# A change to a kernel

A Trainium2 kernel in Tile for eight cores. Each change is traced through the code before it is run; then its result is given, and at the end why.

## The inputs

From the reference program:

~~~python
kernel_name = 'mk_prb_d2_jaxref_r8_1374e3'
~~~

The reference program's inputs, by name, type and shape, before any split over the cores:

~~~text
L0_attn_x: bfloat16 [32, 256, 128]
L0_attn_W_qkv: bfloat16 [128, 384]
L0_attn_W_out: bfloat16 [128, 128]
L0_ffn_router_w: bfloat16 [64, 128]
L0_ffn_e_bias: bfloat16 [64]
L0_ffn_Wg: bfloat16 [64, 128, 64]
L0_ffn_Wu: bfloat16 [64, 128, 64]
L0_ffn_Wd: bfloat16 [64, 64, 128]
L0_ffn_SWg: bfloat16 [128, 128]
L0_ffn_SWu: bfloat16 [128, 128]
L0_ffn_SWd: bfloat16 [128, 128]
L1_attn_Wq: bfloat16 [128, 128]
L1_attn_bq: bfloat16 [128]
L1_attn_Wk: bfloat16 [128, 128]
L1_attn_bk: bfloat16 [128]
L1_attn_Wv: bfloat16 [128, 128]
L1_attn_bv: bfloat16 [128]
L1_attn_Wm1: bfloat16 [256, 128]
L1_attn_bm1: bfloat16 [128]
L1_attn_Wm2: bfloat16 [128, 128]
L1_attn_bm2: bfloat16 [128]
L1_attn_Wo: bfloat16 [256, 128]
L1_attn_bo: bfloat16 [128]
L1_ffn_gate_w: bfloat16 [8, 128]
L1_ffn_w1: bfloat16 [8, 256, 128]
L1_ffn_w2: bfloat16 [8, 128, 256]
L1_ffn_w3: bfloat16 [8, 256, 128]
~~~

## The kernel

This version passes the check below.

~~~python
import numpy as np
import ml_dtypes
import concourse.bass as bass
import concourse.tile as tile
from concourse import mybir
BF = mybir.dt.bfloat16
HF = mybir.dt.float16
I32 = mybir.dt.int32
U16 = mybir.dt.uint16
F32 = mybir.dt.float32
ACT = mybir.ActivationFunctionType
ALU = mybir.AluOpType
AX = mybir.AxisListType
def input_shard_spec():
    eight = (("core_a", "core_b", "hbm"), None, None)
    return {"L0_attn_x": eight, "L0_ffn_Wg": eight, "L0_ffn_Wu": eight, "L0_ffn_Wd": eight,
            "L1_ffn_w1": eight, "L1_ffn_w2": eight, "L1_ffn_w3": eight}
def _constants():
    P = np.arange(128)
    ident = np.eye(128, dtype=np.float32)
    blk = (P[:, None] // 8 == P[None, :] // 8).astype(np.float32)
    M2 = np.arange(256)
    caus = np.concatenate([np.where(M2[None, :] > 2 * P[:, None] + a, -1e30, 0.0) for a in range(2)], 1).astype(np.float32)
    inv = (1.0 / 500000.0 ** (np.arange(0, 8, 2, dtype=np.float32) / 8)).astype(np.float32)
    t = np.arange(256, dtype=np.float32)
    fr = t[:, None] * inv[None, :]
    emb = np.concatenate([fr, fr], -1)
    cos, sin = np.cos(emb), np.sin(emb)
    sc = 8.0 ** -0.5
    order = np.concatenate([2 * P, 2 * P + 1])
    cosq = np.tile(cos[order].T, (16, 1)) * sc
    sinq = np.tile(sin[order].T, (16, 1)) * sc
    ctk = cos.reshape(128, 16)
    stk = sin.reshape(128, 16)
    blkc = (P[:, None] // 8 == np.arange(16)[None, :]).astype(np.float32)
    cat = np.concatenate([ident, blk, blkc, cosq, sinq, ctk, stk], 1).astype(np.float16)
    E = np.arange(64)
    same = (E[:, None] % 2 == E[None, :] % 2).astype(np.float32)
    lower = same * (E[None, :] < E[:, None])
    rows = E[None, :].repeat(64, 0)
    cols = np.stack([32.0 * E, 64.0 * (E // 2), E % 2], 1)
    sort = np.concatenate([same, lower, cols, rows], 1).astype(np.float16)
    return np.concatenate([ident, caus], 1).astype(ml_dtypes.bfloat16), cat, sort
def kernel(tc, ins, outs):
    nc = tc.nc
    V, S, G, T, SY = nc.vector, nc.scalar, nc.gpsimd, nc.tensor, nc.sync
    out = outs[0]
    cb_np, ch_np, cs_np = _constants()
    constb = nc.inline_tensor(cb_np, name="kconstb")
    consth = nc.inline_tensor(ch_np, name="kconsth")
    consts_ = nc.inline_tensor(cs_np, name="kconsts")
    NCONST = ch_np.shape[1]
    coef_dr = nc.dram_tensor("coef_dr", [2, 64, 512], HF)
    gate_dr = nc.dram_tensor("gate_dr", [8, 1024], HF)
    ET = mybir.EngineType
    MAIN = 20
    CH = 4
    with (
        tc.tile_pool(name="w", bufs=1) as wp,
        tc.tile_pool(name="a", bufs=1) as ap_,
        tc.tile_pool(name="r", bufs=2) as rp,
        tc.tile_pool(name="r4", bufs=6) as r4,
        tc.tile_pool(name="cbp", bufs=7) as cbp,
        tc.tile_pool(name="pmp", bufs=1) as pmp,
        tc.tile_pool(name="bp", bufs=3) as bp,
        tc.tile_pool(name="ps", bufs=6, space=bass.MemoryType.PSUM) as pp,
        tc.tile_pool(name="pa", bufs=1, space=bass.MemoryType.PSUM) as pa,
    ):
        cnt = [0]
        def ps(shape=(128, 512), dt=F32):
            cnt[0] += 1
            return pp.tile(list(shape), dt, tag="ps", name=f"ps{cnt[0]}")
        def st(pool, shape, dt=HF, name=None, tag=None):
            cnt[0] += 1
            kw = {"tag": tag} if tag else {}
            return pool.tile(list(shape), dt, name=name or f"t{cnt[0]}", **kw)
        S.preload_act_table_set("natural_log_exp_and_others")
        x_sb = st(wp, [128, 8, 128], BF, name="x_sb")
        xr = ins["L0_attn_x"][:, :, :].rearrange("b (p h) d -> p b (h d)", p=128)
        cbf = st(wp, [128, 640], BF, name="cbf")
        rw_sb = st(wp, [64, 128], BF, name="rw_sb")
        eb_sb = st(wp, [128, 64], BF, name="eb_sb")
        ebc = st(wp, [64, 1], BF, name="ebc")
        csr = st(wp, [64, cs_np.shape[1]], name="csr")
        wqkv = st(wp, [128, 384], BF, name="wqkv")
        cst = st(wp, [128, NCONST], name="cst")
        SY.dma_start(out=x_sb[:, 0:4, :].rearrange("p (b h) d -> p b (h d)", b=2), in_=xr[:, 0:2, :])
        S.dma_start(out=ebc[:], in_=ins["L0_ffn_e_bias"][:].unsqueeze(1))
        SY.dma_start(out=rw_sb[:], in_=ins["L0_ffn_router_w"][:, :])
        S.dma_start(out=cbf[:, 0:128], in_=constb[:, 0:128])
        SY.dma_start(out=eb_sb[:], in_=ins["L0_ffn_e_bias"][:].unsqueeze(0).to_broadcast([128, 64]))
        S.dma_start(out=csr[:], in_=consts_[:, :])
        SY.dma_start(out=x_sb[:, 4:8, :].rearrange("p (b h) d -> p b (h d)", b=2), in_=xr[:, 2:4, :])
        swg, swu, swd = (st(wp, [128, 128], BF, name=n) for n in ("swg", "swu", "swd"))
        wout = st(wp, [128, 128], BF, name="wout")
        wg, wu = (st(bp, [128, 64, 64], BF, tag="big", name=n) for n in ("wg", "wu"))
        wd = st(bp, [128, 32, 128], BF, tag="big", name="wd")
        wsh = [st(wp, [128, 512], BF, name=f"wsh{k}") for k in range(3)]
        bcol = st(wp, [128, 4], BF, name="bcol")
        bo_sb = st(wp, [1, 128], BF, name="bo_sb")
        gw_sb = st(wp, [8, 128], BF, name="gw_sb")
        sq = {}
        for n in ("Wq", "Wk", "Wv", "Wm2"):
            sq[n] = st(wp, [128, 128], BF, name=n)
        for n in ("Wm1", "Wo"):
            sq[n] = st(wp, [128, 2, 128], BF, name=n)
        def mid_loads():
            SY.dma_start(out=swg[:], in_=ins["L0_ffn_SWg"][:, :])
            SY.dma_start(out=swu[:], in_=ins["L0_ffn_SWu"][:, :])
            SY.dma_start(out=swd[:], in_=ins["L0_ffn_SWd"][:, :])
            SY.dma_start(out=wout[:], in_=ins["L0_attn_W_out"][:, :])
        def late_loads():
            SY.dma_start(out=cbf[:, 128:640], in_=constb[:, 128:640])
            SY.dma_start(out=gw_sb[:], in_=ins["L1_ffn_gate_w"][:, :])
            for n in ("Wq", "Wk", "Wv", "Wm2"):
                SY.dma_start(out=sq[n][:], in_=ins["L1_attn_" + n][:, :])
            for n in ("Wm1", "Wo"):
                SY.dma_start(out=sq[n][:], in_=ins["L1_attn_" + n][:, :].rearrange("(a p) d -> p a d", p=128))
            for j, n in enumerate(("bq", "bv", "bm1", "bm2")):
                SY.dma_start(out=bcol[:, j:j + 1], in_=ins["L1_attn_" + n][:].unsqueeze(1))
            SY.dma_start(out=bo_sb[:], in_=ins["L1_attn_bo"][:].unsqueeze(0))
        l1raw = st(wp, [128, 3, 256], BF, name="l1raw")
        l1sh = st(wp, [128, 768], BF, name="l1sh")
        l1w = st(wp, [128, 8, 768], BF, name="l1w")
        def l1_loads():
            for k, n in enumerate(("w1", "w3")):
                SY.dma_start(out=l1raw[:, k, :], in_=ins["L1_ffn_" + n][0, :, :].rearrange("(p a) d -> p (a d)", a=2))
            SY.dma_start(out=l1raw[:, 2, :], in_=ins["L1_ffn_w2"][0, :, :])
        def l1_transpose():
            p = ps((128, 6, 128), BF)
            for q in range(6):
                k, aa = q // 2, q % 2
                T.transpose(p[:, q, :], l1raw[:, k, 128 * aa:128 * aa + 128] if k < 2 else l1raw[:, 2, aa::2], ident)
            S.copy(l1sh[:], p[:].rearrange("p q f -> p (q f)"))
        def l1_gather():
            with tc.collective(replica_groups=[list(range(8))], shared_outs=[l1w[:]], sems=1) as cc:
                (recv,) = cc.sems
                cc.remote_dma_broadcast_einops(l1w[:], l1sh[:], remote_sem=recv, repeat="R p f -> S p R f")
                cc.wait_inc(recv, 16, acquire=[l1w[:]])
        def l1_w(e, k, aa):
            return l1w[:, e, 256 * k + 128 * aa:256 * k + 128 * aa + 128]
        ident = cbf[:, 0:128]
        caus = cbf[:, 128:640]
        idh = cst[:, 0:128]
        blkc = cst[:, 128:272]
        cosq = cst[:, 272:528]
        sinq = cst[:, 528:784]
        ctk = cst[:, 784:800].rearrange("p (a j) -> p a j", a=2)
        stk = cst[:, 800:816].rearrange("p (a j) -> p a j", a=2)
        same, lower = csr[:, 0:64], csr[:, 64:128]
        ecol, dcol, parc = csr[:, 128:129], csr[:, 129:130], csr[:, 130:131]
        iota64 = csr[:, 131:195]
        def load_shards():
            for k, n in enumerate(("Wg", "Wu")):
                SY.dma_start(out=wsh[k][:].rearrange("p (e i) -> p e i", e=8), in_=ins["L0_ffn_" + n][:, :, :].rearrange("e h i -> h e i"))
            SY.dma_start(out=wsh[2][:].rearrange("p (s h) -> p s h", s=4), in_=ins["L0_ffn_Wd"][:, :, :].rearrange("(s b) i h -> (b i) s h", b=2))
            SY.dma_start(out=cst[:], in_=consth[:, :])
            SY.dma_start(out=wqkv[:], in_=ins["L0_attn_W_qkv"][:, :])
        def gather_weights(k):
            full = (wg, wu, wd)[k][:].rearrange("p a b -> p (a b)").rearrange("p (r f) -> p r f", r=8)
            with tc.collective(replica_groups=[list(range(8))], shared_outs=[full], sems=1) as cc:
                (recv,) = cc.sems
                cc.remote_dma_broadcast_einops(full, wsh[k][:], remote_sem=recv, repeat="R p f -> S p R f")
                cc.wait_inc(recv, 16, acquire=[full])
        load_shards()
        for k in range(3):
            gather_weights(k)
        accs = [pa.tile([128, 4, 128], F32, name=f"acc{z}") for z in range(2)]
        zrow = st(wp, [1, 640], BF, name="zrow")
        G.memset(zrow[:], 0.0)
        ones1 = st(wp, [1, 128], name="ones1")
        G.memset(ones1[:], 1.0)
        onec = st(wp, [128, 1], name="onec")
        G.memset(onec[:], 1.0)
        epsc = st(wp, [128, 4], F32, name="epsc")
        G.memset(epsc[:, 2:3], -1e-6)
        G.memset(epsc[:, 3:4], 1e-6)
        G.memset(epsc[:, 0:1], 1e-5)
        G.memset(epsc[:, 1:2], -1.0)
        def accmm(i, lhsT, rhs):
            T.matmul(accs[i // 4][:, i % 4, :], lhsT, rhs, start=False, stop=True, skip_group_check=True)
        for hb in range(2):
            T.matmul(accs[hb][:], zrow[:, 512:640], zrow[:, 0:512], start=True, stop=True, skip_group_check=True)
        rst = st(ap_, [64, 6], F32, name="rst")
        rmv = st(ap_, [64, 2], F32, name="rmv")
        V.bn_stats(rst[:], rw_sb[:])
        V.bn_aggr(rmv[:], rst[:])
        rwh, rwl = st(ap_, [64, 128], BF, name="rwh"), st(ap_, [64, 128], BF, name="rwl")
        V.tensor_scalar(rwh[:], rw_sb[:], rmv[:, 0:1], None, ALU.subtract)
        V.scalar_tensor_tensor(rwl[:], rw_sb[:], rmv[:, 0:1], rwh[:], ALU.subtract, ALU.subtract)
        p = ps((128, 2, 64), BF)
        T.transpose(p[:, 0, :], rwh[:], ident[0:64, 0:64])
        T.transpose(p[:, 1, :], rwl[:], ident[0:64, 0:64])
        rwT = st(ap_, [128, 2, 64], BF, name="rwT")
        S.copy(rwT[:], p[:])
        stt = st(ap_, [128, 8, 6], F32, name="bst")
        mv = st(ap_, [128, 8, 2], F32, name="mv")
        rstd = st(ap_, [128, 8], F32, name="rstd")
        lnv = st(ap_, [128, 8], F32, name="lnv")
        nmr = st(ap_, [128, 8], F32, name="nmr")
        nrs = st(ap_, [128, 8], F32, name="nrs")
        xn = st(ap_, [128, 8, 128], name="xn")
        xT = st(ap_, [128, 8, 128], BF, name="xT")
        xnT = st(ap_, [128, 1024], name="xnT")
        for hb in range(2):
            i4 = slice(4 * hb, 4 * hb + 4)
            p = ps((128, 4, 128), BF)
            for i in range(4 * hb, 4 * hb + 4):
                T.transpose(p[:, i - 4 * hb, :], x_sb[:, i, :], ident)
            S.copy(xT[:, i4, :], p[:])
        plog = ps((128, 8, 64))
        def ln0a(hb):
            i4 = slice(4 * hb, 4 * hb + 4)
            R4 = range(4 * hb, 4 * hb + 4)
            for i in R4:
                V.bn_stats(stt[:, i, :], x_sb[:, i, :])
            for i in R4:
                V.bn_aggr(mv[:, i, :], stt[:, i:i + 1, :])
            S.activation(lnv[:, i4], mv[:, i4, 1], ACT.Ln, bias=epsc[:, 0:1])
            S.activation(rstd[:, i4], lnv[:, i4], ACT.Exp, scale=-0.5)
            V.tensor_scalar(nrs[:, i4], rstd[:, i4], -1.0, None, ALU.mult)
            for i in R4:
                for j in range(2):
                    T.matmul(plog[:, i, :], xT[:, i, :], rwT[:, j, :], start=(j == 0), stop=(j == 1))
        def ln0b(hb, act):
            i4 = slice(4 * hb, 4 * hb + 4)
            R4 = range(4 * hb, 4 * hb + 4)
            V.tensor_tensor(nmr[:, i4], nrs[:, i4], mv[:, i4, 0], ALU.mult)
            for i in R4:
                if i % 4 < act:
                    S.activation(xn[:, i, :], x_sb[:, i, :], ACT.Identity, bias=nmr[:, i:i + 1], scale=rstd[:, i:i + 1])
                else:
                    V.tensor_scalar(xn[:, i, :], x_sb[:, i, :], mv[:, i, 0:1], rstd[:, i:i + 1], ALU.subtract, ALU.mult)
            p = ps((128, 4, 128), HF)
            for i in R4:
                T.transpose(p[:, i - 4 * hb, :], xn[:, i, :], idh)
            S.copy(xnT[:, 512 * hb:512 * hb + 512], p[:].rearrange("p a b -> p (a b)"))
        perm = idx = rrow = None
        def rank_experts():
            nonlocal perm, idx, rrow
            ebf = st(wp, [64, 1], F32, name="ebf")
            V.tensor_copy(ebf[:], ebc[:])
            parf = st(wp, [64, 1], F32, name="parf")
            V.tensor_copy(parf[:], parc)
            rk = st(wp, [64, 2], F32, name="rk")
            tmpr = st(wp, [64, 2, 64], name="tmpr")
            V.scalar_tensor_tensor(tmpr[:, 0, :], eb_sb[0:64, :], ebf[:], same, ALU.is_gt, ALU.mult, accum_out=rk[:, 0:1])
            V.scalar_tensor_tensor(tmpr[:, 1, :], eb_sb[0:64, :], ebf[:], lower, ALU.is_equal, ALU.mult, accum_out=rk[:, 1:2])
            rank = st(wp, [64, 1], F32, name="rank")
            V.tensor_tensor(rank[:], rk[:, 0:1], rk[:, 1:2], ALU.add)
            slotv = st(wp, [64, 1], F32, name="slotv")
            V.scalar_tensor_tensor(slotv[:], rank[:], 2.0, parf[:], ALU.mult, ALU.add)
            rank1 = st(wp, [64, 1], name="rank1")
            V.tensor_scalar(rank1[:], rank[:], 1.0, None, ALU.add)
            perm = st(wp, [64, 64], name="perm")
            V.tensor_scalar(perm[:], iota64, slotv[:], None, ALU.is_equal)
            yield
            pg_ = st(wp, [64, 4, 8, 16], name="pg_")
            S.copy(pg_[:], perm[:].rearrange("p (c j) -> p c j", c=4).unsqueeze(2).to_broadcast([64, 4, 8, 16]))
            pd_ = st(wp, [64, 2, 2, 4, 16], name="pd_")
            for b in range(2):
                S.copy(pd_[:, :, b, :, :], perm[:].rearrange("p (k s b) -> p k s b", k=2, b=2)[:, :, :, b].unsqueeze(2).to_broadcast([64, 2, 4, 16]))
            pidx = ps((128, 6))
            for c in range(4):
                T.matmul(pidx[:, c:c + 1], pg_[:, c, :, :].rearrange("p g j -> p (g j)"), ecol, start=True, stop=True)
            for c in range(2):
                T.matmul(pidx[:, 4 + c:5 + c], pd_[:, c, :, :, :].rearrange("p b g j -> p (b g j)"), dcol, start=True, stop=True)
            prow = ps((1, 64))
            T.matmul(prow[:], rank1[:], idh[0:64, 0:64], start=True, stop=True)
            yield
            idx = st(wp, [128, 4, 2], U16, name="idx")
            V.tensor_copy(idx[:, 0:2, :].rearrange("p a b -> p (a b)"), pidx[:, 0:4])
            V.tensor_copy(idx[:, 2:4, 0], pidx[:, 4:6])
            V.tensor_scalar(idx[:, 2:4, 1], pidx[:, 4:6], 32.0, None, ALU.add)
            rrow = st(wp, [1, 64], F32, name="rrow")
            V.tensor_copy(rrow[:], prow[:])
            yield
        ws = [[None] * 2 for _ in range(3)]
        def sort_weights(k, q):
            raw = (wg, wu, wd)[k]
            t = st(wp, [128, 32, 64], BF, name=f"ws{k}{q}")
            ws[k][q] = t
            r_ = raw[:].bitcast(F32)
            if k == 2:
                r_ = r_.rearrange("p s (q d) -> p (s q) d", q=2)
            G.indirect_copy(t[:].bitcast(F32), r_, idx[:, (2 if k == 2 else 0) + q, :], True)
        def pair_w(s):
            q, j = s // 16, s % 16
            return (ws[0][q][:, 2 * j:2 * j + 2, :].rearrange("p a b -> p (a b)"),
                    ws[1][q][:, 2 * j:2 * j + 2, :].rearrange("p a b -> p (a b)"),
                    ws[2][q][:].rearrange("p (q s) d -> p s q d", q=2)[:, j, :, :])
        coefs, coefTs, kreg = [], [None, None], [None, None]
        def router(hb):
            i4 = slice(4 * hb, 4 * hb + 4)
            sc = st(rp, [128, 4, 64], F32, tag="sc")
            for j in range(4):
                S.activation(sc[:, j, :], plog[:, 4 * hb + j, :], ACT.Exp, scale=nrs[:, 4 * hb + j:4 * hb + j + 1])
            S.activation(sc[:], sc[:], ACT.Ln, bias=1.0)
            S.activation(sc[:], sc[:], ACT.Exp, scale=-1.0)
            yield
            sfc = st(rp, [128, 4, 64], F32, tag="sfc")
            V.tensor_tensor(sfc[:], sc[:], eb_sb[:].unsqueeze(1).to_broadcast([128, 4, 64]), ALU.add)
            yield
            sv = sfc[:].rearrange("p t (g k) -> p (t g) k", k=8)
            h4, l4 = st(rp, [128, 32, 4], F32, tag="h4"), st(rp, [128, 32, 4], F32, tag="l4")
            V.tensor_tensor(h4[:], sv[:, :, 0:4], sv[:, :, 4:8], ALU.max)
            yield
            V.tensor_tensor(l4[:], sv[:, :, 0:4], sv[:, :, 4:8], ALU.min)
            yield
            h2, l2 = st(rp, [128, 32, 2], F32, tag="rh2"), st(rp, [128, 32, 2], F32, tag="rl2")
            V.tensor_tensor(h2[:], h4[:, :, 0:2], h4[:, :, 2:4], ALU.min)
            yield
            V.tensor_tensor(l2[:], l4[:, :, 0:2], l4[:, :, 2:4], ALU.max)
            yield
            V.tensor_tensor(l2[:], l2[:], h2[:], ALU.max)
            yield
            V.tensor_tensor(h2[:], h4[:, :, 0:2], h4[:, :, 2:4], ALU.max)
            yield
            g1, g2 = st(rp, [128, 32], F32, tag="g1"), st(rp, [128, 32], F32, tag="g2")
            V.tensor_tensor(g1[:], h2[:, :, 0], h2[:, :, 1], ALU.min)
            yield
            V.tensor_tensor(g2[:], l2[:, :, 0], l2[:, :, 1], ALU.max)
            yield
            V.tensor_tensor(g2[:], g2[:], g1[:], ALU.max)
            yield
            V.tensor_tensor(g1[:], h2[:, :, 0], h2[:, :, 1], ALU.max)
            yield
            gs = st(rp, [128, 4, 8], F32, tag="gs")
            V.tensor_tensor(gs[:].rearrange("p t g -> p (t g)"), g1[:], g2[:], ALU.add)
            yield
            gm8 = st(rp, [128, 4, 8], F32, tag="gm8")
            for j in range(4):
                V.max(gm8[:, j, :], gs[:, j, :])
            yield
            gmask = st(rp, [128, 32], F32, tag="gmask")
            V.tensor_tensor(gmask[:].rearrange("p (t g) -> p t g", g=8), gs[:], gm8[:, :, 3:4].to_broadcast([128, 4, 8]), ALU.is_ge)
            yield
            V.tensor_tensor(sv, sv, gmask[:].unsqueeze(2).to_broadcast([128, 32, 8]), ALU.mult)
            yield
            em8 = st(rp, [128, 4, 8], F32, tag="em8")
            rep = st(rp, [128, 4, 64], F32, tag="rep")
            ssum = st(rp, [128, 4], F32, tag="ssum")
            for j in range(4):
                V.max(em8[:, j, :], sfc[:, j, :])
            yield
            for j in range(4):
                V.match_replace(rep[:, j, :], em8[:, j, :], sfc[:, j, :], -1e30)
            yield
            for j in range(4):
                V.scalar_tensor_tensor(sc[:, j, :], rep[:, j, :], -1e29, sc[:, j, :], ALU.is_le, ALU.mult, accum_out=ssum[:, j:j + 1])
            yield
            V.tensor_scalar(ssum[:], ssum[:], 1e-20, 0.4, ALU.add, ALU.mult)
            yield
            V.reciprocal(ssum[:], ssum[:])
            yield
            coef = st(rp, [128, 4, 64], tag="coef")
            V.tensor_tensor(coef[:], sc[:], ssum[:].unsqueeze(2).to_broadcast([128, 4, 64]), ALU.mult)
            yield
            p = ps((64, 4, 128), HF)
            for j in range(4):
                T.transpose(p[:, j, :], coef[:, j, :], idh)
            pk = ps((1, 64))
            for j in range(4):
                T.matmul(pk[:], onec[:], coef[:, j, :], start=(j == 0), stop=(j == 3))
            ct = st(ap_, [64, 512], name=f"coefT{hb}")
            S.copy(ct[:], p[:].rearrange("p a b -> p (a b)"))
            coefTs[hb] = ct
            kv_ = st(rp, [1, 64], F32, tag="kv_")
            V.scalar_tensor_tensor(kv_[:], pk[:], 0.0, rrow[:], ALU.is_gt, ALU.mult)
            km = st(rp, [1, 1], F32, tag="km")
            V.tensor_reduce(km[:], kv_[:], AX.X, ALU.max)
            ki = st(ap_, [1, 1], I32, name=f"ki{hb}")
            V.tensor_copy(ki[:], km[:])
            kreg[hb] = ki
            yield
        cbt = {}
        def cb_view(hb, s):
            return cbt[(hb, s // CH)][:, s % CH, :]
        def cb_load(eng, hb, c0, n, dst):
            for b in range(2):
                src = coef_dr[hb, :, :].rearrange("(s b) t -> b s t", b=2)[b, c0:c0 + n, :].unsqueeze(0).to_broadcast([64, n, 512])
                eng.dma_start(out=dst[64 * b:64 * b + 64, 0:n, :], in_=src)
        def coef_dma(hb):
            p = ps((64, 512))
            T.matmul(p[:], perm[:], coefTs[hb][:], start=True, stop=True)
            cs_ = st(ap_, [64, 512], name=f"coefS{hb}")
            S.copy(cs_[:], p[:])
            SY.dma_start(out=coef_dr[hb, :, :], in_=cs_[:])
        def cb_main(hb, lo, hi):
            for c in range(lo, hi):
                t = cbt[(hb, c)] = st(cbp, [128, CH, 512], tag="cb", name=f"cb{hb}{c}")
                cb_load(SY, hb, CH * c, CH, t)
        wrot = st(ap_, [128, 256], BF, name="wrot")
        a = wrot[:].rearrange("p (h j) -> p h j", j=8)
        bsrc = wqkv[:, 0:256].rearrange("p (h j) -> p h j", j=8)
        G.tensor_scalar(a[:, :, 0:4], bsrc[:, :, 4:8], -1.0, None, ALU.mult)
        G.tensor_copy(a[:, :, 4:8], bsrc[:, :, 0:4])
        kf = st(ap_, [128, 8, 128], name="kf")
        vo = st(ap_, [128, 8, 144], name="vo")
        G.memset(vo[:, :, 128:144], 1.0)
        qf = st(ap_, [128, 1024], name="qf")
        lastexp = [None]
        def feat(fo, u1, u2):
            x0 = st(rp, [128, 512], tag="rx0")
            V.tensor_tensor(x0[:], u1[:], u2[:], ALU.add)
            ex = st(rp, [128, 512], tag="rex")
            lastexp[0] = S.activation(ex[:], x0[:], ACT.Exp)
            x1 = st(rp, [128, 512], tag="rx1")
            V.tensor_scalar(x1[:], x0[:], 1.0, None, ALU.add)
            yield
            V.scalar_tensor_tensor(fo, ex[:], 1.0, x1[:], ALU.min, ALU.max)
        def attn0(hb):
            i4 = slice(4 * hb, 4 * hb + 4)
            pk, pkr, pv = ps((128, 4, 128)), ps((128, 4, 128)), ps((128, 4, 128))
            for j in range(4):
                i = 4 * hb + j
                lt = xnT[:, 128 * i:128 * i + 128]
                T.matmul(pk[:, j, :], lt, wqkv[:, 128:256], start=True, stop=True)
                T.matmul(pkr[:, j, :], lt, wrot[:, 128:256], start=True, stop=True)
                T.matmul(pv[:, j, :], lt, wqkv[:, 256:384], start=True, stop=True)
            S.copy(vo[:, i4, 0:128], pv[:])
            pq, pqr = ps(), ps()
            T.matmul(pq[:], wqkv[:, 0:128], xnT[:, 512 * hb:512 * hb + 512], start=True, stop=True)
            T.matmul(pqr[:], wrot[:, 0:128], xnT[:, 512 * hb:512 * hb + 512], start=True, stop=True)
            yield
            t1, t2 = st(rp, [128, 512], tag="rt1"), st(rp, [128, 512], tag="rt2")
            for tt, pz, tb in ((t1, pk, ctk), (t2, pkr, stk)):
                for b2 in range(2):
                    V.tensor_tensor(
                        tt[:, 256 * b2:256 * b2 + 256].rearrange("p (a h j) -> p a h j", a=2, j=8),
                        pz[:, 2 * b2:2 * b2 + 2, :].rearrange("p a (h j) -> p a h j", j=8),
                        tb.unsqueeze(2).to_broadcast([128, 2, 16, 8]), ALU.mult)
            yield
            fk = feat(kf[:, i4, :].rearrange("p a b -> p (a b)"), t1, t2)
            next(fk)
            t1, t2 = st(rp, [128, 512], tag="rt1"), st(rp, [128, 512], tag="rt2")
            for tt, pz, tb in ((t1, pq, cosq), (t2, pqr, sinq)):
                V.tensor_tensor(tt[:].rearrange("p (b t) -> p b t", b=2), pz[:].rearrange("p (b t) -> p b t", b=2),
                                tb.unsqueeze(1).to_broadcast([128, 2, 256]), ALU.mult)
            yield
            fq = feat(qf[:, 512 * hb:512 * hb + 512], t1, t2)
            next(fq)
            yield
            drain([fk])
            drain([fq])
        def attn0_tail(hb):
            pkv = ps((128, 2, 144))
            for b2 in range(2):
                for j in range(2):
                    i = 4 * hb + 2 * b2 + j
                    T.matmul(pkv[:, b2, :], kf[:, i, :], vo[:, i, :], start=(j == 0), stop=(j == 1))
            kvm = st(rp, [128, 2, 144], tag="kvm")
            V.tensor_tensor(kvm[:], pkv[:], blkc.unsqueeze(1).to_broadcast([128, 2, 144]), ALU.mult)
            yield
            yield
            pn, pd = ps((128, 4, 128)), ps((128, 4, 16))
            for j in range(4):
                qs = qf[:, 512 * hb + 128 * j:512 * hb + 128 * j + 128]
                T.matmul(pd[:, j, :], qs, kvm[:, j // 2, 128:144], start=True, stop=True)
            for j in range(4):
                qs = qf[:, 512 * hb + 128 * j:512 * hb + 128 * j + 128]
                T.matmul(pn[:, j, :], qs, kvm[:, j // 2, 0:128], start=True, stop=True)
            dm = st(rp, [128, 4, 16], F32, tag="dm")
            V.tensor_scalar(dm[:], pd[:], 1e-6, None, ALU.max)
            V.reciprocal(dm[:], dm[:])
            yield
            on = st(rp, [128, 4, 128], tag="on")
            V.tensor_tensor(on[:].rearrange("p a (h j) -> p a h j", j=8), pn[:].rearrange("p a (h j) -> p a h j", j=8),
                            dm[:].unsqueeze(3).to_broadcast([128, 4, 16, 8]), ALU.mult)
            yield
            yield
            p = ps((128, 4, 128), HF)
            for j in range(4):
                T.transpose(p[:, j, :], on[:, j, :], idh)
            onT = st(rp, [128, 4, 128], tag="onT")
            S.copy(onT[:], p[:])
            yield
            yield
            for j in range(4):
                accmm(4 * hb + j, onT[:, j, :], wout[:])
            yield
        mulc = [0]
        lastmm = [None]
        def mul_eng(frac):
            mulc[0] += frac
            if mulc[0] >= 1:
                mulc[0] -= 1
                return G
            return V
        class Unit:
            def __init__(self, w, rhs, base, cbv=None, frac=0.0, nat=False, pre=None):
                self.w, self.rhs, self.base, self.cbv, self.frac, self.nat, self.pre = w, rhs, base, cbv, frac, nat, pre
            def a1(self):
                if self.pre:
                    self.pre()
                lg, lu, self.wd = self.w()
                rg, ru = self.rhs()
                pg, pu = ps(), ps()
                T.matmul(pg[:], lg, rg, start=True, stop=True)
                lastmm[0] = T.matmul(pu[:], lu, ru, start=True, stop=True).ins
                sg = st(rp, [128, 512], tag="sg")
                S.activation(sg[:], pg[:], ACT.Silu)
                self.pu, self.sg = pu, sg
            def a2(self):
                self.h = st(r4, [128, 512], tag="h")
                V.tensor_tensor(self.h[:], self.pu[:], self.sg[:], ALU.mult)
            def a3(self):
                if self.cbv is not None:
                    h2_ = st(r4, [128, 512], tag="h2")
                    mul_eng(self.frac).tensor_tensor(h2_[:], self.h[:], self.cbv(), ALU.mult)
                    self.h = h2_
            def b(self):
                unit_b(self.h, self.wd, self.base, self.nat)
        def unit_b(h, wdn, base, nat=False):
            for j in range(4):
                c0 = 256 * (j // 2) + j % 2
                accmm(base + j, h[:, c0:256 * (j // 2) + 256:2] if nat else h[:, 128 * j:128 * j + 128], wdn)
        def xh(hb):
            return xnT[:, 512 * hb:512 * hb + 512]
        def shared0(hb):
            return Unit(lambda: (swg[:], swu[:], swd[:]), lambda: (xh(hb), xh(hb)), 4 * hb)
        def routed0(hb, s, cbv, frac):
            return Unit(lambda: pair_w(s), lambda: (xh(hb), xh(hb)), 4 * hb, cbv, frac)
        def step(fillers):
            while fillers:
                try:
                    if lastmm[0] is None:
                        next(fillers[0])
                    else:
                        with tc.issue_after(lastmm[0]):
                            next(fillers[0])
                    return
                except StopIteration:
                    fillers.pop(0)
        def drain(fillers):
            while fillers:
                step(fillers)
        def run_units(units, fillers=(), lag=4, rest=True):
            lists = [f if isinstance(f, list) else [f] for f in fillers]
            lastmm[0] = None
            for n in range(len(units) + lag):
                if n < len(units):
                    units[n].a1()
                if 0 <= n - 1 < len(units):
                    units[n - 1].a2()
                if 0 <= n - 2 < len(units):
                    units[n - 2].a3()
                if n >= lag:
                    units[n - lag].b()
                for f in lists:
                    step(f)
            if rest:
                for f in lists:
                    drain(f)
        def chunks(hb):
            n = kreg[hb]
            K = nc.values_load(n[0:1, 0:1], min_val=0, max_val=32, engines=[ET.PE, ET.Activation, ET.DVE, ET.Pool])
            def extra(c0):
                if c0 >= 32:
                    return
                with tc.If(K > c0):
                    cx = st(ap_, [128, CH, 512], name=f"cx{hb}{c0}", tag="cxr")
                    cb_load(G, hb, c0, CH, cx)
                    run_units([routed0(hb, s, (lambda s=s: cx[:, s - c0, :]), 0.4) for s in range(c0, c0 + CH)])
                    extra(c0 + CH)
            extra(MAIN)
        sqT = fold = bqk = bm1f = bh = bl = gwT = None
        def prep_small():
            nonlocal sqT, fold, bqk, bm1f, bh, bl, gwT
            p = ps((128, 4, 128), BF)
            for j, n in enumerate(("Wq", "Wk", "Wv", "Wm2")):
                T.transpose(p[:, j, :], sq[n][:], ident)
            yield
            sqT = st(wp, [128, 4, 128], BF, name="sqT")
            S.copy(sqT[:], p[:])
            p = ps((128, 4, 128))
            T.matmul(p[:, 0, :], sqT[:, 0, :], sqT[:, 1, :], start=True, stop=True)
            T.matmul(p[:, 1, :], sqT[:, 2, :], sq["Wo"][:, 1, :], start=True, stop=True)
            T.matmul(p[:, 2, :], sqT[:, 3, :], sq["Wo"][:, 0, :], start=True, stop=True)
            T.matmul(p[:, 3, 0:1], sqT[:, 1, :], bcol[:, 0:1], start=True, stop=True)
            yield
            fold = st(wp, [128, 3, 128], name="fold")
            S.copy(fold[:, 0:2, :], p[:, 0:2, :])
            S.mul(fold[:, 2, :], p[:, 2, :], 0.25)
            bqk = st(wp, [128, 1], F32, name="bqk")
            V.tensor_copy(bqk[:], p[:, 3, 0:1])
            bm1f = st(wp, [128, 1], F32, name="bm1f")
            V.tensor_copy(bm1f[:], bcol[:, 2:3])
            p = ps((1, 128))
            T.matmul(p[:], bcol[:, 3:4], sq["Wo"][:, 0, :], start=True, stop=False)
            T.matmul(p[:], bcol[:, 1:2], sq["Wo"][:, 1, :], start=False, stop=False)
            T.matmul(p[:], ones1[:, 0:1], bo_sb[:], start=False, stop=True)
            bh, bl = st(wp, [1, 128], name="bh"), st(wp, [1, 128], name="bl")
            V.tensor_copy(bh[:], p[:])
            V.tensor_tensor(bl[:], p[:], bh[:], ALU.subtract)
            p = ps((128, 8), BF)
            T.transpose(p[:], gw_sb[:], ident[0:8, 0:8])
            gwT = st(wp, [128, 8], BF, name="gwT")
            V.tensor_copy(gwT[:], p[:])
            yield
        x1T = st(ap_, [128, 4, 260], name="x1T")
        G.memset(x1T[:, :, 0:4], 0.0)
        xn1 = st(ap_, [128, 8, 128], name="xn1")
        magic = st(wp, [128, 4], I32, name="magic")
        G.memset(magic[:], 0x5F3759DF)
        def x1tile(i):
            return x1T[:, i // 2, 4 + i % 2:260:2]
        def x1half(hb, w=0):
            return x1T[:, 2 * hb:2 * hb + 2, 4 - w:260 - w]
        def ln1(hb):
            acc = accs[hb]
            st1 = st(rp, [128, 4, 6], F32, tag="st1")
            mv1 = st(rp, [128, 4, 2], F32, tag="mv1")
            for i in range(4):
                V.bn_stats(st1[:, i, :], acc[:, i, :])
            yield
            for i in range(4):
                V.bn_aggr(mv1[:, i, :], st1[:, i:i + 1, :])
            ve = st(rp, [128, 4], F32, tag="ve")
            V.tensor_scalar(ve[:], mv1[:, :, 1], 1e-5, None, ALU.add)
            ti = st(rp, [128, 4], I32, tag="ti")
            V.tensor_scalar(ti[:], ve[:].bitcast(I32), 1, None, ALU.logical_shift_right)
            y0 = st(rp, [128, 4], I32, tag="y0")
            V.tensor_tensor(y0[:], magic[:], ti[:], ALU.subtract)
            yy = y0[:].bitcast(F32)
            for _ in range(2):
                a = st(rp, [128, 4], F32, tag="nra")
                V.tensor_tensor(a[:], yy, yy, ALU.mult)
                V.scalar_tensor_tensor(a[:], a[:], -0.5, ve[:], ALU.mult, ALU.mult)
                yield
                y1 = st(rp, [128, 4], F32, tag="nry")
                V.scalar_tensor_tensor(y1[:], a[:], 1.5, yy, ALU.add, ALU.mult)
                yy = y1[:]
            rs1 = yy
            nb1 = st(rp, [128, 4], F32, tag="nb1")
            V.scalar_tensor_tensor(nb1[:], mv1[:, :, 0], -1.0, rs1, ALU.mult, ALU.mult)
            yield
            for i in range(4):
                if i % 2:
                    S.activation(xn1[:, 4 * hb + i, :], acc[:, i, :], ACT.Identity, bias=nb1[:, i:i + 1], scale=rs1[:, i:i + 1])
                else:
                    V.tensor_scalar(xn1[:, 4 * hb + i, :], acc[:, i, :], mv1[:, i, 0:1], rs1[:, i:i + 1], ALU.subtract, ALU.mult)
            yield
            yield
            p = ps((128, 4, 128), HF)
            for j in range(4):
                T.transpose(p[:, j, :], xn1[:, 4 * hb + j, :], idh)
            S.copy(x1T[:, 2 * hb:2 * hb + 2, 4:260].rearrange("p b (c t) -> p b t c", t=2), p[:].rearrange("p (b t) c -> p b t c", b=2))
        gbs = [None, None]
        def gate(hb):
            pgt = ps((128, 4, 8))
            for i in range(4):
                T.matmul(pgt[:, i, :], x1tile(4 * hb + i), gwT[:], start=True, stop=True)
            yield
            lg = st(rp, [128, 4, 8], F32, tag="lg")
            V.tensor_copy(lg[:], pgt[:])
            gm = st(rp, [128, 4, 8], F32, tag="gm")
            for i in range(4):
                V.max(gm[:, i, :], lg[:, i, :])
            th = st(rp, [128, 4], F32, tag="th")
            V.tensor_tensor(th[:], gm[:, :, 1], gm[:, :, 0], ALU.subtract)
            yield
            S.activation(th[:], th[:], ACT.Tanh, scale=0.5)
            yield
            w2_ = st(rp, [128, 4], F32, tag="w2_")
            V.tensor_scalar(w2_[:], th[:], 0.5, 0.5, ALU.mult, ALU.add)
            c1 = st(rp, [128, 4, 8], F32, tag="c1")
            c2 = st(rp, [128, 4, 8], F32, tag="c2")
            V.tensor_tensor(c1[:], lg[:], gm[:, :, 0:1].to_broadcast([128, 4, 8]), ALU.is_ge)
            V.tensor_tensor(c1[:], c1[:], th[:].unsqueeze(2).to_broadcast([128, 4, 8]), ALU.mult)
            V.tensor_tensor(c2[:], lg[:], gm[:, :, 1:2].to_broadcast([128, 4, 8]), ALU.is_ge)
            V.tensor_tensor(c2[:], c2[:], w2_[:].unsqueeze(2).to_broadcast([128, 4, 8]), ALU.mult)
            gwt = st(rp, [128, 4, 8], tag="gwt")
            V.tensor_tensor(gwt[:], c2[:], c1[:], ALU.subtract)
            yield
            yield
            p = ps((8, 4, 128), HF)
            for i in range(4):
                T.transpose(p[:, i, :], gwt[:, i, :], idh)
            yield
            gT = st(rp, [8, 512], tag="gT")
            V.tensor_copy(gT[:].rearrange("p (b c t) -> p b t c", b=2, t=2), p[:].rearrange("p (b t) c -> p b t c", b=2))
            gbs[hb] = st(bp, [128, 8, 512], tag="big", name=f"gb{hb}")
            SY.dma_start(out=gate_dr[:, 512 * hb:512 * hb + 512], in_=gT[:])
            for c in range(2):
                SY.dma_start(out=gbs[hb][:, 4 * c:4 * c + 4, :],
                             in_=gate_dr[4 * c:4 * c + 4, 512 * hb:512 * hb + 512].unsqueeze(0).to_broadcast([128, 4, 512]))
        isd = float(1.0 / np.sqrt(128.0))
        qp = st(ap_, [128, 1024], name="qp")
        vp = st(ap_, [128, 8, 128], name="vp")
        def attn1(hb):
            p = ps()
            T.matmul(p[:], fold[:, 0, :], x1half(hb), start=True, stop=True)
            S.activation(qp[:, 512 * hb:512 * hb + 512], p[:], ACT.Identity, bias=bqk[:])
            p = ps((128, 4, 128))
            for j in range(4):
                b, c = 2 * hb + j // 2, j % 2
                T.matmul(p[:, j, :], x1T[:, b, 4 + 128 * c:132 + 128 * c], fold[:, 1, :], start=True, stop=True)
            S.copy(vp[:, 4 * hb:4 * hb + 4, :], p[:])
            yield
            yield
            m8 = st(rp, [128, 4, 8], F32, tag="m8")
            regs = []
            for b in (2 * hb, 2 * hb + 1):
                psc = ps((128, 2, 256))
                for a in range(2):
                    rg = psc[:, a, :]
                    T.matmul(rg, qp[:, 256 * b + a:256 * b + 256:2], x1T[:, b, 4:260], start=True, stop=False, skip_group_check=True)
                    T.matmul(rg, ident, caus[:, 256 * a:256 * a + 256], start=False, stop=True, skip_group_check=True)
                    V.max(m8[:, len(regs), :], rg)
                    regs.append(rg)
            yield
            nm = st(rp, [128, 4], F32, tag="nm")
            V.tensor_scalar(nm[:], m8[:, :, 0], -isd, None, ALU.mult)
            yield
            exs, rsum = [], st(rp, [128, 4], F32, tag="rsum")
            for k_, rg in enumerate(regs):
                ex = st(rp, [128, 256], F32, tag=("rt1", "rt2", "rx0", "rx1")[k_])
                S.activation(ex[:], rg, ACT.Exp, bias=nm[:, k_:k_ + 1], scale=isd)
                exs.append(ex)
            pbs = []
            yield
            for k_, rg in enumerate(regs):
                V.scalar_tensor_tensor(exs[k_][:], rg, m8[:, k_, 7:8], exs[k_][:], ALU.is_ge, ALU.mult, accum_out=rsum[:, k_:k_ + 1])
            V.reciprocal(rsum[:], rsum[:])
            yield
            for bb in range(2):
                pb = st(rp, [128, 2, 256], tag="rex")
                for a in range(2):
                    k_ = 2 * bb + a
                    V.tensor_scalar(pb[:, a, :], exs[k_][:], rsum[:, k_:k_ + 1], None, ALU.mult)
                pbs.append(pb)
            yield
            yield
            for bb in range(2):
                b = 2 * hb + bb
                p = ps((128, 2, 2, 128), HF)
                for a in range(2):
                    for c in range(2):
                        T.transpose(p[:, a, c, :], pbs[bb][:, a, 128 * c:128 * c + 128], idh)
                pT = st(rp, [128, 2, 2, 128], tag="kvm")
                S.copy(pT[:], p[:])
                pbs[bb] = pT
            yield
            yield
            for bb in range(2):
                b = 2 * hb + bb
                for a in range(2):
                    for c in range(2):
                        accmm(2 * b + a, pbs[bb][:, a, c, :], vp[:, 2 * b + c, :])
            yield
            for z in (bh, bl):
                T.matmul(accs[hb][:], ones1[:], z[:].unsqueeze(1).to_broadcast([1, 4, 128]), start=False, stop=True, skip_group_check=True)
            yield
        def local1(hb):
            pend = None
            for w in range(1, 5):
                p = ps()
                T.matmul(p[:], sq["Wm1"][:, 0, :], x1half(hb), start=True, stop=False)
                T.matmul(p[:], sq["Wm1"][:, 1, :], x1half(hb, w), start=False, stop=True)
                sw = st(rp, [128, 512], tag="on")
                S.activation(sw[:], p[:], ACT.Silu, bias=bm1f[:])
                if pend is not None:
                    unit_b(pend, fold[:, 2, :], 4 * hb, True)
                pend = sw
                yield
            unit_b(pend, fold[:, 2, :], 4 * hb, True)
            yield
        def gather(hb):
            y = st(ap_, [128, 4, 128], BF, name=f"y{hb}")
            V.tensor_copy(y[:], accs[hb][:])
            every = st(bp, [128, 8, 512], BF, tag="big", name=f"every{hb}")
            with tc.collective(replica_groups=[list(range(8))], shared_outs=[every[:]], sems=1) as cc:
                (recv,) = cc.sems
                cc.remote_dma_broadcast_einops(every[:], y[:].rearrange("p a b -> p (a b)"), remote_sem=recv, repeat="R p f -> S p R f")
                cc.wait_inc(recv, 16, acquire=[every[:]])
            ov = out[:, :, :].rearrange("(r z b) (p h) d -> z p r b (h d)", z=2, b=2, p=128)
            for r in range(8):
                SY.dma_start(out=ov[hb][:, r, :, :], in_=every[:, r, :].rearrange("p (b d) -> p b d", b=2))
        def alternate(*gs):
            gs = list(gs)
            while gs:
                for g in list(gs):
                    try:
                        next(g)
                    except StopIteration:
                        gs.remove(g)
        PAD = {ET.Pool}
        def moe1(hb, pool_from):
            xcs = {}
            def mkxc(e):
                if e < 8 and e not in xcs:
                    xc = st(r4, [128, 2, 256], tag="xc")
                    (G if e >= pool_from else V).tensor_tensor(xc[:], x1half(hb), gbs[hb][:, e, :].rearrange("p (b t) -> p b t", b=2), ALU.mult)
                    xcs[e] = xc
            def mk(e, aa):
                def pre():
                    for z in range(3):
                        mkxc(e + z)
                return Unit(lambda: (l1_w(e, 0, aa), l1_w(e, 1, aa), l1_w(e, 2, aa)), lambda: (x1half(hb), xcs[e][:]),
                            4 * hb, nat=True, pre=pre if aa == 0 else None)
            return [mk(e, aa) for e in range(8) for aa in range(2)]
        with tc.manual_schedule(engines=PAD):
            ln0a(0)
            rk_ = rank_experts()
            next(rk_)
            r0, r1 = router(0), router(1)
            next(r0)
            ln0a(1)
            next(rk_)
            next(r1)
            ln0b(0, 4)
            next(rk_)
            a0, a1 = attn0(0), attn0(1)
            l1_loads()
            for _ in range(6):
                next(r0)
            ln0b(1, 4)
            next(a0)
            for q in range(2):
                for k in range(3):
                    sort_weights(k, q)
            drain([r0])
            coef_dma(0)
            mid_loads()
            cb_main(0, 0, 5)
            l1_transpose()
            for i in range(8):
                accmm(i, xT[:, i, :], ident)
            next(a1)
            alternate(a0, a1)
            late_loads()
            def route1():
                yield from r1
                coef_dma(1)
                cb_main(1, 0, 2)
                yield
            rt = [route1()]
            with tc.issue_after(lastexp[0].ins):
                run_units([shared0(0), shared0(1)] + [routed0(0, s, (lambda s=s: cb_view(0, s)), 0.6 if s < 14 else 0.0) for s in range(MAIN)],
                          [[attn0_tail(0), prep_small()], [attn0_tail(1)], rt, rt])
        l1_gather()
        cb_main(1, 2, 5)
        chunks(0)
        f0 = [ln1(0), gate(0), attn1(0)]
        g0 = [local1(0)]
        with tc.manual_schedule(engines=PAD):
            run_units([routed0(1, s, (lambda s=s: cb_view(1, s)), 0.6 if s > 3 else 0.0) for s in range(MAIN)], [f0], rest=False)
        chunks(1)
        f1 = [ln1(1), gate(1), local1(1), attn1(1)]
        with tc.manual_schedule(engines=PAD):
            run_units(moe1(0, 0), [f0 + g0, f1], rest=False)
            drain(f0)
            drain(g0)
        gather(0)
        with tc.manual_schedule(engines=PAD):
            run_units(moe1(1, 4), [f1])
        gather(1)
~~~

## The check

Each version is built for the chip and then run in the instruction-level simulator with its race detector on. The run must end, and the outputs must be finite and agree with the reference within bounds. A version can fail by a data race, a semaphore race, a deadlock, NaN or inf, wrong values, a read of memory that it has not written, or a refusal by the build. The simulator fills memory that was never written with NaN and refuses most reads of bytes that still belong to an earlier tile. Tile gives a tile its slot at its first write; tiles of one tag take their slots in the order in which the code first writes them, while other ready work may be reordered; a deadlock over slots is found when the kernel is built. The race detector takes semaphore waits and drains, with what follows from them, as order. Queue order serves between TensorE's matmuls and transposes, except in the row-tile case below; on another engine it does not order a compute instruction's write after an earlier compute instruction's read, whatever the distance. It also counts as data races, when nothing orders them, two engines on one PSUM bank and 32-partition quadrant, reads included; two matmuls from different row tiles of one tiling mode into one bank and quadrant; and two Pool instructions in which different Q7 cores both read or both write the same 16 partitions, the cores being counted from each operand's start partition. A wait on an engine's compute instruction covers its earlier compute instructions. Most reads of SBUF or PSUM bytes last written under another tensor's name are refused, padding included.

## Change 1, to the kernel above

~~~diff
--- before.py
+++ after.py
@@ -400,12 +400,12 @@
         G.memset(vo[:, :, 128:144], 1.0)
         qf = st(ap_, [128, 1024], name="qf")
         lastexp = [None]
-        def feat(fo, u1, u2):
-            x0 = st(rp, [128, 512], tag="rx0")
+        def feat(fo, u1, u2, tags):
+            x0 = st(rp, [128, 512], tag=tags[0])
             V.tensor_tensor(x0[:], u1[:], u2[:], ALU.add)
-            ex = st(rp, [128, 512], tag="rex")
+            ex = st(rp, [128, 512], tag=tags[1])
             lastexp[0] = S.activation(ex[:], x0[:], ACT.Exp)
-            x1 = st(rp, [128, 512], tag="rx1")
+            x1 = st(rp, [128, 512], tag=tags[2])
             V.tensor_scalar(x1[:], x0[:], 1.0, None, ALU.add)
             yield
             V.scalar_tensor_tensor(fo, ex[:], 1.0, x1[:], ALU.min, ALU.max)
@@ -431,14 +431,14 @@
                         pz[:, 2 * b2:2 * b2 + 2, :].rearrange("p a (h j) -> p a h j", j=8),
                         tb.unsqueeze(2).to_broadcast([128, 2, 16, 8]), ALU.mult)
             yield
-            fk = feat(kf[:, i4, :].rearrange("p a b -> p (a b)"), t1, t2)
+            fk = feat(kf[:, i4, :].rearrange("p a b -> p (a b)"), t1, t2, ("rx0", "rex", "rx1"))
             next(fk)
             t1, t2 = st(rp, [128, 512], tag="rt1"), st(rp, [128, 512], tag="rt2")
             for tt, pz, tb in ((t1, pq, cosq), (t2, pqr, sinq)):
                 V.tensor_tensor(tt[:].rearrange("p (b t) -> p b t", b=2), pz[:].rearrange("p (b t) -> p b t", b=2),
                                 tb.unsqueeze(1).to_broadcast([128, 2, 256]), ALU.mult)
             yield
-            fq = feat(qf[:, 512 * hb:512 * hb + 512], t1, t2)
+            fq = feat(qf[:, 512 * hb:512 * hb + 512], t1, t2, ("sg", "onT", "on"))
             next(fq)
             yield
             drain([fk])
@@ -785,7 +785,7 @@
                         next(g)
                     except StopIteration:
                         gs.remove(g)
-        PAD = {ET.Pool}
+        PAD = {ET.Pool, ET.DVE, ET.PE, ET.Activation}
         def moe1(hb, pool_from):
             xcs = {}
             def mkxc(e):
~~~

### Trace

1. Hunks in order.
- `feat` takes `tags`. x0, ex and x1 go to `tags[0..2]` of pool `rp` (bufs=2).
- The k call passes ("rx0","rex","rx1"), which are the old names.
- The q call passes ("sg","onT","on"). These are [128,512] fp16, 1024 bytes per partition.
- `PAD` grows from Pool to Pool, DVE, PE and Activation. It feeds all four `tc.manual_schedule(engines=PAD)` blocks, so those engines now keep the written order there. No semaphore or index changes.

2. Size and names. "sg" is otherwise [128,512] fp16, "onT" is [128,4,128] fp16, and "on" is [128,4,128] or (in `local1`) [128,512] fp16, 1024 bytes each. No tag grows, so SBUF is unchanged. Each tile is written whole before it is read: x0 by the add, ex by Exp, x1 by `tensor_scalar`. DVE and ACT on SBUF are legal writers.

3. With a fixed order, a slot can deadlock if the release of a tile stands behind the allocation that needs it on the same engine, or behind a cross-engine chain. Run `alternate(a0, a1)`:
- a0: rt1#1, rt2#1. a1: rt1#2, rt2#2.
- a0: fk writes rx0#1, rex#1, rx1#1, and its add reads rt1#1. Then rt1#3 and rt2#3 take the freed slots.
- a1: rx0#2, rex#2, rx1#2, then rt1#4 and rt2#4.
- a0: fq. a1: fq.
- a0: `drain([fk])`, `drain([fq])`. a1 likewise.

With the old tags, fq of a0 would write rx1#3 on DVE while rx1#1 waits for the `scalar_tensor_tensor` of `drain([fk])`, later on DVE: a cycle. Now fq writes sg#1, onT#1, on#1, and a1 writes #2 of each. At most two of any tag are alive before the drains.

4. Does a later user of sg, onT or on get stuck? The next writers are `Unit.a1` (sg), then `attn0_tail` (on, onT), all written after both drains. sg#1 is released by Exp and by x1's `tensor_scalar`; on#1 and onT#1 by the drained product. All precede, so this closes. The Exp in `lastexp[0]` is still that of a1's fq, ahead of `issue_after`.

5. PSUM tag "ps" has 6 slots, taken from a free pool. First block:
- `ln0a(0)` writes plog (1 live). `rank_experts` adds pidx and prow (3). `next(r1)` ends plog, and the third `next(rk_)` ends pidx and prow.
- Both `ln0b` calls take one and free it with `S.copy`.
- `next(a0)` takes pk, pkr, pv, pq, pqr (5). `S.copy(vo...)` frees pv (4).
- `drain([r0])` adds p and pk, making 6; both end inside that step.
- `coef_dma(0)` and `l1_transpose` reach 5 and return to 4.

6. `next(a1)` adds pk, pkr (6), and then pv would be a seventh. Is this a deadlock? PE stops at the first pv matmul of a1. The releases of a0's pk and pkr are the four `V.tensor_tensor` in a0's second step. Between the end of r0 and those, DVE has nothing from `next(a1)`, which contains only matmuls and one `S.copy`. So the four run: they need only pk, pkr, ctk, stk and fresh rt slots.

Two slots open for pv and pq. pqr then takes the one freed by `S.copy(vo...)` of pv, or pq shares that luck with a0's q products. The ACT order holds nothing between `l1sh` and that copy. The wait goes one way only. This reads the fixed order as one per engine; a single order across the four engines would stall here, but the `engines=` argument and separate instruction streams speak for the former.

7. First `run_units`, iteration n. Trace-live ps tiles are pu(n-1), pg(n), pu(n), and Silu ends pg(n) while `a2` ends pu(n-1).
- Fillers at n=2: pn0, pd0, pn1, pd1. Each pd is ended by its `dm` in the same step, so the peak with pu(n) is 4.
- Router tail p and pk: at most 5. At n=3, `a1`: pu, pg, pu, pn0, pn1 = 5.
- `prep_small` carries one p between steps, starting after `attn0_tail(0)`: 4.

8. Other tags there. sg(n) is read at n+1 by `a2` and its slot is reused at n+2: fine. h is written at n+1 and last read by `a3` at n+2 for a routed unit, by `b` at n+4 for a shared one, reused at n+7; h2 at n+2, read at n+4. on, onT, kvm and dm are two per tag for the two tails. Router tags: r0 took one, r1 one. cb: 5 + 2 of 7 slots.

9. Second block, 24 filler steps. `ln1(0)` has six yields, so step 7 ends it and starts `gate(0)`; step 13 ends that and starts `attn1(0)`. Step 15 takes two psc, read by Exp at step 17 and by `scalar_tensor_tensor` at step 18. Peak is pu, pg, pu, psc, psc = 5. rt1, rt2, rx0, rx1 hold one fp32 [128,256] tile each (1024 bytes); rex gets two pb, kvm two pT. Step 24 issues the bh and bl matmuls.

nra and nry: two each per `ln1`, and the last nry is read by xn1 before `ln1(1)` starts in the third block.

10. Third block, 20 iterations. `local1(0)` writes "on" on ACT; `unit_b(pend)` reads the previous tile in that step, before a third is written. It finishes at step 6. `local1(1)` starts at step 13, so the two never compete. `attn1(1)` starts at step 18, so step 20 leaves two psc alive across `gather(0)`. xc(e+2) is made at unit 2e, and xc(e) is last read at unit 2e+1: within 6 slots.

11. Fourth block: iteration 1 has two psc plus pu, pg, pu = 5, and iteration 2's filler ends the psc. `mkxc` for e<4 is on DVE ahead of its matmul and needs only x1T and gbs[1], both produced earlier. big: gbs0, gbs1, every0, then every1 after gbs0's last reader. No stall.

12. Races: could the new order lose a wait? Tile derives waits from accesses and slot releases whatever the order. PSUM bank sharing is serialised the same way: psc is read by DVE, ACT, then DVE, and the accumulators are ordered by tile dependency. The `issue_after` edges point from later to earlier instructions on PE and ACT, so they agree with the fixed order. Values are untouched.

13. Weighing. The riskiest place is the seventh ps tile in `next(a1)`; it closes because a0's `V.tensor_tensor` over `pk` and `pkr` is next on DVE and needs nothing from the stalled matmul. The fixed order's one real cycle, rx1 between fk and fq, is removed by the new tags. The remaining doubt is how strictly the manual order is kept. The forecast is a pass, with a build deadlock as the alternative.

Verdict before the run: it passes the check (chance of passing: 82 in 100).

### Result

The version passed the check.

## Why change 1 passed

A near version deadlocked:

~~~text
concourse.bass_interp.DeadlockException: Deadlock detected!
Tile t139_547 (needed by I-548, InstActivation from kernel.py::407) is waiting for a slot of tag 'rex' of pool 'r' (bufs=2); all of that tag's slots are held by t129_527, t134_537.
Tile t140_549 (needed by I-550, InstTensorScalarPtr from kernel.py::409) is waiting for a slot of tag 'rx1' of pool 'r' (bufs=2); all of that tag's slots are held by t130_529, t135_539.
If the tiles on a line above must be live at the same time, raise bufs= for their tag or give some of them another tag.
[cut]
~~~

From that version to this one:

~~~diff
--- before.py
+++ after.py
@@ -401,10 +401,10 @@
         qf = st(ap_, [128, 1024], name="qf")
         lastexp = [None]
-        def feat(fo, u1, u2):
-            x0 = st(rp, [128, 512], tag="rx0")
+        def feat(fo, u1, u2, tags):
+            x0 = st(rp, [128, 512], tag=tags[0])
             V.tensor_tensor(x0[:], u1[:], u2[:], ALU.add)
-            ex = st(rp, [128, 512], tag="rex")
+            ex = st(rp, [128, 512], tag=tags[1])
             lastexp[0] = S.activation(ex[:], x0[:], ACT.Exp)
-            x1 = st(rp, [128, 512], tag="rx1")
+            x1 = st(rp, [128, 512], tag=tags[2])
             V.tensor_scalar(x1[:], x0[:], 1.0, None, ALU.add)
             yield
@@ -432,5 +432,5 @@
                         tb.unsqueeze(2).to_broadcast([128, 2, 16, 8]), ALU.mult)
             yield
-            fk = feat(kf[:, i4, :].rearrange("p a b -> p (a b)"), t1, t2)
+            fk = feat(kf[:, i4, :].rearrange("p a b -> p (a b)"), t1, t2, ("rx0", "rex", "rx1"))
             next(fk)
             t1, t2 = st(rp, [128, 512], tag="rt1"), st(rp, [128, 512], tag="rt2")
@@ -439,5 +439,5 @@
                                 tb.unsqueeze(1).to_broadcast([128, 2, 256]), ALU.mult)
             yield
-            fq = feat(qf[:, 512 * hb:512 * hb + 512], t1, t2)
+            fq = feat(qf[:, 512 * hb:512 * hb + 512], t1, t2, ("sg", "onT", "on"))
             next(fq)
             yield
~~~

With Vector and Activation in `PAD`, those engines keep the written order, and `alternate(a0, a1)` writes `next(fk)` and then `next(fq)` for both halves before either generator reaches `drain([fk])`. The `ex` and `x1` tiles live until `V.scalar_tensor_tensor(fo, ex[:], 1.0, x1[:], ALU.min, ALU.max)`, which runs only in those drains. Four `feat` calls are therefore open at once, against `bufs=2` in pool `rp`.

The line that keeps it right is `fq = feat(..., t1, t2, ("sg", "onT", "on"))`: two k tiles stay on "rex" and "rx1", two q tiles go to "onT" and "on", and no tag holds more than two. The next writers of the borrowed tags, `Unit.a1` and `attn0_tail`, are written after the drains.

The near version lacks only these lines. Its message has t139_547 waiting for 'rex', held by t129_527 and t134_537, and t140_549 for 'rx1', held by t130_529 and t135_539. `st` numbers tiles as they are made, and each k step makes five (x0, ex, x1 and the next t1, t2), so t129 and t134 are `ex` of the two k calls and t139 is `ex` of the first q call; t130, t135 and t140 are their `x1`. The releasing product is written later on Vector than the `x1` write that waits, so the order closes a cycle. The rule, a slot freed only after its tile's last use, here a read, fits the message and the code.

On a chip. No chip run of this version is shown, and a pass in the simulator leaves that open.

The trace in hindsight. Step 3 decided it, and rightly: old tags make `x1` of the q call wait for a product behind it on Vector, and the near version's message confirms that for 'rx1' and adds 'rex'.

Step 5's "`drain([r0])` adds p and pk, making 6" holds on a recount: a0 keeps pk, pkr, pq and pqr after `S.copy(vo...)`, and the drain writes two more.

Step 9's "Step 24 issues the bh and bl matmuls" holds too: `ln1` ends in step 7, `gate` in 13, where `attn1(0)` starts, and the matmuls stand before its twelfth yield, in step 24.

Step 6 leaned on a guess about per-engine order; the pass settles that doubt.

To carry over. When a change puts more engines under `tc.manual_schedule`, count for each tag the tiles still open when the next one is written, across interleaved generators, against `bufs`. Where a tag is borrowed, check that its next writer comes after the last reader.
